# A change to a kernel

A Trainium2 kernel in raw Bass. Each change is traced through the code before it is run; then its result is given, and at the end why.

## The inputs

From the reference program:

~~~python
kernel_name = 'mk_metaformer_d2_conv_nhwc256_r4_c0e1d2'
~~~

The reference program's inputs, by name, type and shape:

~~~text
x: float32 [32, 16, 16, 64]
L0_conv_w1: float32 [3, 3, 64, 64]
L0_conv_b1: float32 [64]
L0_conv_w2: float32 [3, 3, 64, 64]
L0_conv_b2: float32 [64]
L0_ffn_router_w: float32 [8, 64]
L0_ffn_w1: float32 [8, 64, 64]
L0_ffn_b1: float32 [8, 64]
L0_ffn_w2: float32 [8, 64, 64]
L0_ffn_b2: float32 [8, 64]
L1_conv_Wd: float32 [8, 64, 64]
L1_conv_Wc: float32 [64, 512]
L1_conv_bc: float32 [64]
L1_ffn_Wr: float32 [64, 8]
L1_ffn_br: float32 [8]
L1_ffn_W1: float32 [8, 64, 64]
L1_ffn_b1: float32 [8, 64]
L1_ffn_g1: float32 [8, 64]
L1_ffn_be1: float32 [8, 64]
L1_ffn_m1: float32 [8, 64]
L1_ffn_v1: float32 [8, 64]
L1_ffn_W2: float32 [8, 64, 64]
L1_ffn_b2: float32 [8, 64]
L1_ffn_g2: float32 [8, 64]
L1_ffn_be2: float32 [8, 64]
L1_ffn_m2: float32 [8, 64]
L1_ffn_v2: float32 [8, 64]
L1_ffn_Wo: float32 [8, 64, 64]
L1_ffn_bo: float32 [8, 64]
~~~

## The kernel

This version passes the check below. Parts that the changes do not touch are left out, as marked.

~~~python
from contextlib import ExitStack
import concourse.bass as bass
from concourse import mybir
ALU = mybir.AluOpType
ACT = mybir.ActivationFunctionType
AX = mybir.AxisListType
F32 = mybir.dt.float32
F32R = mybir.dt.float32r
P = 128
B, H, W, C = 32, 16, 16, 64
E = 8
T = 4
# ... lines 13 to 15 left out
NB = NP // 2
T2 = 2 * T
NG = 4
GP = NP // NG
# ... lines 20 to 33 left out
def wait(eng, sem, value):
    if isinstance(value, int) and value <= 0:
        return
    eng.wait_ge(sem, value)
def rep(ap, axis, n):
    shape = list(ap.shape)
    shape[axis] = n
    return ap.broadcast_to(shape)
def metaformer_kernel(nc, a, out):
    ctx = ExitStack()
    with ctx:
        def sb(name, shape, dt=F32):
            return ctx.enter_context(nc.sbuf_tensor(name, shape, dt))
# ... lines 47 to 67 left out
        rank = sb("rank", [P, T2 * E])
        neg_half = sb("neg_half", [P, 16])
        pos_half = sb("pos_half", [P, 16])
        eps_vec = sb("eps_vec", [P, 2 * T2])
# ... lines 72 to 78 left out
        b2m = sb("b2m", [T2 * E, T2, C])
# ... lines 80 to 109 left out
        root = sb("root", [P, NP])
        Ac = sb("Ac", [P, NP, C])
        YZ = sb("YZ", [P, NP, 2, C])
        Zd = sb("Zd", [P, NP, P])
        Td = sb("Td", [P, NP, P])
        u_sum = sb("u_sum", [P, NP])
        u_own = sb("u_own", [P, NP, 2])
        z_own = sb("z_own", [P, NP, 2])
        yv = sb("yv", [C, 4, NP, 2])
        g1 = sb("g1", [C, NP * 2])
        g2 = sb("g2", [C, NP, 2])
        gsig = sb("gsig", [P, NP])
        gspread = sb("gspread", [P, NP, C])
        xc = sb("xc", [P, T2, C])
        xnb = sb("xnb", [P, 2, T2, C])
        xs = sb("xs", [P, 3, CH])
        scaled = sb("scaled", [P, 2, 2, 2, 2 * P])
        yTs = sb("yTs", [P, CH])
        yTf = sb("yTf", [P, 2, 2 * P])
        one1 = sb("one1", [P, T2 * E])
        m12 = sb("m12", [P, 6, T2])
        tmp, raw1, one2, diff = (bank[7][:, T2 * E * n:T2 * E * (n + 1)] for n in range(4, 8))
        both = sb("both", [P, T2 * E])
        cw = sb("cw", [P, T2 * E])
        cT = sb("cT", [T2 * E, 2, P])
        c_dram = nc.dram_tensor("c_dram", [NB, 2, E, CH], F32)
# ... lines 136 to 143 stand in the diff
        ln_sq = [Td_flat[:, 4 * P + T2 * (C + 1) * st:4 * P + T2 * (C + 1) * (st + 1)].rearrange("p (t c) -> p t c", c=C + 1)
                 for st in range(2)]
        fsum = sb("fsum", [P, T2, C])
        feat = Td_flat[:, 13 * P:15 * P].rearrange("p (j n) -> p j n", n=C)
        featT = Td[0:C, 0:4, :].rearrange("p i n -> p (i n)")
        fl = sb("fl", [P, 4, T, E])
        fm = sb("fm", [P, 4, T])
        whl = sb("whl", [P, T, 2, E], F32R)
        wT = sb("wT", [2 * E, T * P], F32R)
        wspread = YZ[:, :, :, :].rearrange("p (k i) t c -> p k (i t c)", k=KP).rearrange("p k (u t n) -> p k u t n", u=2, t=T)
        b2sel = sb("b2sel", [P, KP, 2, E])
        u16 = sb("u16", [2 * E, C])
        ctab = sb("ctab", [P, T * C])
        S = sem
        x_in = [S(f"x_in{g}") for g in range(NG)]
        x_first = [S(f"x_first{half}") for half in range(2)]
        w_gate, w_moe, w_conv, w_ffn, w_vec = S("w_gate"), S("w_moe"), S("w_conv"), S("w_ffn"), S("w_vec")
        consts, consts_v, zeroed = S("consts"), S("consts_v"), S("zeroed")
        vecs_ready, cols_ready = S("vecs_ready"), S("cols_ready")
        neg_shift_dup = S("neg_shift_dup")
        w_hi, router_ready, f2_scaled, b2_sel, diag_zero = (S(n) for n in ("w_hi", "router_ready", "f2_scaled", "b2_sel", "diag_zero"))
        own_zero = S("own_zero")
        bn_step, bn_pow, s2_spread = S("bn_step"), S("bn_pow"), S("s2_spread")
        conv_wT, conv_wTs, conv_v, conv_vs = S("conv_wT"), S("conv_wTs"), S("conv_v"), S("conv_vs")
        tok_stats_taken = S("tok_stats_taken")
        tok_mean_var = S("tok_mean_var")
# ... lines 170 to 213 left out
        moe_var_eps = S("moe_var_eps")
        moe_rstd_ready = S("moe_rstd_ready")
        moe_centred = S("moe_centred")
        moe_normed = S("moe_normed")
        moe_residual = S("moe_residual")
        tok_T = S("tok_T")
        tok_T_copied = S("tok_T_copied")
        logits_done = S("logits_done")
        route_step = S("route_step")
        route_tanh = S("route_tanh")
        c_T = S("c_T")
        bias_in = S("bias_in")
        c_copied = S("c_copied")
        c_written = S("c_written")
        c_spread = [S(f"c_spread{k}") for k in range(KP)]
        hidden_done = S("hidden_done")
        hidden_gelu = S("hidden_gelu")
        hidden_scaled = S("hidden_scaled")
        second_done = S("second_done")
        moe_y_copied = S("moe_y_copied")
        moe_y_back = S("moe_y_back")
        moe_added = S("moe_added")
        ln_summed = [S(f"ln_summed{st}") for st in range(2)]
        ln_centred = [S(f"ln_centred{st}") for st in range(2)]
        ln_squared = [S(f"ln_squared{st}") for st in range(2)]
        ln_var_ready = [S(f"ln_var_ready{st}") for st in range(2)]
# ... lines 240 to 245 stand in the diff
        conv_copied = S("conv_copied")
        mix_back_done = S("mix_back_done")
        mix_added = S("mix_added")
        ffn_T = S("ffn_T")
        ffn_T_copied = S("ffn_T_copied")
        batch_sum = S("batch_sum")
        rt_tensor = S("rt_tensor")
        rt_logits = S("rt_logits")
        rt_vector = S("rt_vector")
        rt_scalar = S("rt_scalar")
        rt_exp_table = S("rt_exp_table")
        rt_spread = S("rt_spread")
        rt_copied_vector = S("rt_copied_vector")
        rt_copied_scalar = S("rt_copied_scalar")
        const_added = S("const_added")
        layer1_done = S("layer1_done")
        layer1_relu = S("layer1_relu")
        layer2_done = S("layer2_done")
        layer2_scaled = S("layer2_scaled")
        layer3_done = S("layer3_done")
        ffn_y_copied = S("ffn_y_copied")
        ffn_y_back = S("ffn_y_back")
        ffn_added = S("ffn_added")
        stored = S("stored")
        x_dram = a["x"].rearrange("b h w c -> (b h w c)").rearrange("(i p n) -> p i n", p=P, n=T * C)
        o_dram = out.rearrange("b h w c -> (b h w c)").rearrange("(i p n) -> p i n", p=P, n=T * C)
        def blk(t, b):
            return t[:, bass.ds(2 * b, 2), :].rearrange("p i (t c) -> p (i t) c", c=C)
        STEPS = 2 * ROUNDS
        def ns_group(n):
            return 2 * (n // STEPS) + n % 2
        def ns_last(n):
            return n % STEPS >= STEPS - 2
        def z_moves(n):
            return sum(not ns_last(m) for m in range(n))
        GRAM_BANK, Y0_BANK = (0, 1, 6, 6), (2, 3, 6, 6)
        HP = NP // 2
        COL_ZU, COL_W, COL_C1, COL_C2 = 0, 2 * NP, 4 * NP, 6 * NP
        COL_VECS = 8 * NP
        def halves(j):
# ... lines 286 to 291 stand in the diff
            for half in range(2):
                first = slice(GP // 2 * half, GP // 2 * (half + 1))
                sp.dma_start(x[:, first, :], x_dram[:, first, :]).then_inc(x_first[half], 16)
            for g in range(1, NG):
                sp.dma_start(x[:, GP * g:GP * (g + 1), :], x_dram[:, GP * g:GP * (g + 1), :]).then_inc(x_in[g], 16)
            sp.dma_start(gw1[:, :], a["L0_conv_w1"][1, 1]).then_inc(w_gate, 16)
            sp.dma_start(gw2[:, :], a["L0_conv_w2"][1, 1]).then_inc(w_gate, 16)
            sp.wait_ge(zeroed, 2)
            for name in VECS:
                sp.dma_start(vec_rows[ROW[name]:ROW[name] + KP, :],
                             a[name].rearrange("(k two) h -> k (two h)", two=2)).then_inc(w_vec, 16)
            for half in range(2):
                s = slice(C * half, C * (half + 1))
                sp.dma_start(vec_rows[ROW_GB1:ROW_GB1 + 1, s], a["L0_conv_b1"].rearrange("(a c) -> a c", a=1)).then_inc(w_vec, 16)
                sp.dma_start(vec_rows[ROW_GB2:ROW_GB2 + 1, s], a["L0_conv_b2"].rearrange("(a c) -> a c", a=1)).then_inc(w_vec, 16)
                sp.dma_start(vec_rows[ROW_ROUTER:ROW_B1, s], a["L0_ffn_router_w"]).then_inc(w_vec, 16)
                sp.dma_start(vec_rows[ROW_B1:NROWS, s], a["L0_ffn_b1"]).then_inc(w_vec, 16)
                sp.dma_start(vec_rows[ROW_BC:ROW_BC + 1, s], a["L1_conv_bc"].rearrange("(a c) -> a c", a=1)).then_inc(w_vec, 16)
            for half in range(2):
                s = slice(C * half, C * (half + 1))
                sp.dma_start(w1f[s, :].rearrange("p (e h) -> p e h", e=E), a["L0_ffn_w1"].rearrange("e c h -> c e h")).then_inc(w_moe, 16)
                sp.dma_start(w2[s, :, :], a["L0_ffn_w2"].rearrange("e h c -> h e c")).then_inc(w_moe, 16)
                sp.dma_start(wd[s, :, :], a["L1_conv_Wd"].rearrange("(k two) c e -> two c k e", two=2)[half]).then_inc(w_conv, 16)
            for th in range(2):
                for it in range(T):
                    first = T * E * th + it
                    sp.dma_start(b2m[first:first + T * (E - 1) + 1:T, T * th + it, :], a["L0_ffn_b2"]).then_inc(w_moe, 16)
            sp.dma_start(wc[:, :, :], a["L1_conv_Wc"].rearrange("o (d e) -> o d e", d=8)).then_inc(w_conv, 16)
            for half in range(2):
                s = slice(C * half, C * (half + 1))
# ... lines 322 to 328 left out
            sp.dma_start(br[:, :], rep(a["L1_ffn_br"].rearrange("(a e) -> a e", a=1), 0, P)).then_inc(w_ffn, 16)
            for b in range(NB):
# ... lines 331 to 333 left out
                for k in range(KP):
                    wait(sp, hidden_scaled, KP * (b - 2) + k + 1)
                    wait(sp, c_spread[k], 32 * b)
                    for th in range(2):
                        sp.dma_start(spread[b % 2][halves(th), 2 * k:2 * k + 2, :, :].rearrange("p e i n -> p (e i n)"),
                                     rep(c_dram.ap()[b, th, 2 * k:2 * k + 2].rearrange("(a e) n -> a (e n)", a=1), 0, C)).then_inc(c_spread[k], 16)
# ... lines 340 to 345 left out
        def pair_of(product, n):
            if product == "layer1":
                at = 2 * n - 1 + max(0, (n - 3) // 4) if n else 0
            elif product == "layer2":
                at = 2 * n + 2 + max(0, (n - 2) // 4)
            else:
                at = 9 * n + 13
            return pair[(3, 1, 0)[at % 3]]
        @block.gpsimd
        def _(pool):
            g = nc.gpsimd
            g.memset(neg_half[:, :], -0.5).then_inc(consts, 1)
            g.memset(pos_half[:, :], 0.5).then_inc(consts, 1)
            g.memset(eps_vec[:, 0:T2], EPS_C).then_inc(consts, 1)
            g.memset(eps_vec[:, T2:2 * T2], EPS_T).then_inc(consts, 1)
# ... lines 361 to 380 left out
            for tile, value, step in ((two_ident, 1.0, (0, -C)), (two_ident15, 1.5, (0, -C)), (half_mean, 1.0 / B, (0, -C, C))):
                for base in step:
# ... lines 383 to 390 left out
            def tok_rstd(gr):
                pool.wait_ge(tok_mean_var, gr + 1)
                wait(pool, tok_rstd_ready, gr)
                g.tensor_scalar(veps[:, :], mv2[:, gr % 2, :, 1], EPS_C, None, ALU.add).then_inc(tok_var_eps, 1)
                pool.wait_ge(tok_var_eps, gr + 1)
                wait(pool, tok_normed, gr)
                g.tensor_tensor(rstd[:, :], veps[:, :], neg_half[:, :], ALU.pow).then_inc(tok_rstd_ready, 1)
            def centre_rows(gr):
# ... lines 399 to 401 left out
                g.tensor_tensor(xcc[gr % 2][:, :, :], xn[:, GP * gr:GP * (gr + 1), :],
                                rep(rmean[:, gr % 2, :].rearrange("p (n o) -> p n o", o=1), 2, M), ALU.subtract).then_inc(rows_centred, 1)
# ... lines 404 to 414 left out
            g.tensor_tensor(root[:, :], trm[:, :], pos_half[:, :], ALU.pow).then_inc(root_trace, 1)
# ... lines 416 to 421 left out
            for i, n in enumerate("12"):
                g.tensor_scalar(bn_t[:, 2 * i, :], col("L1_ffn_v" + n), EPS_BN, None, ALU.add).then_inc(bn_step, 1)
            for i in range(2):
                pool.wait_ge(bn_step, i + 1)
                g.tensor_tensor(bn_t[:, 2 * i + 1, :], bn_t[:, 2 * i, :], neg_half[:, 0:KP], ALU.pow).then_inc(bn_pow, 1)
            for i, (n, bn) in enumerate((("1", bn1), ("2", bn2))):
                pool.wait_ge(bn_pow, i + 1)
                k = 2 + 4 * i
                g.tensor_tensor(bn[:, 0, :], bn_t[:, 2 * i + 1, :], col("L1_ffn_g" + n), ALU.mult).then_inc(bn_step, 1)
                g.tensor_tensor(bn_t[:, 2 * i, :], col("L1_ffn_b" + n), col("L1_ffn_m" + n), ALU.subtract).then_inc(bn_step, 1)
                pool.wait_ge(bn_step, k + 2)
                g.tensor_tensor(bn_t[:, 2 * i + 1, :], bn_t[:, 2 * i, :], bn[:, 0, :], ALU.mult).then_inc(bn_step, 1)
                pool.wait_ge(bn_step, k + 3)
                g.tensor_tensor(bn[:, 1, :], bn_t[:, 2 * i + 1, :], col("L1_ffn_be" + n), ALU.add).then_inc(bn_step, 1)
            pool.wait_ge(bn_step, 10)
            g.tensor_scalar(bn2[:, 2, :], bn2[:, 1, :], -1.0, None, ALU.mult).then_inc(bn_step, 1)
            def moe_x1(b):
# ... lines 439 to 442 left out
                gb = rep(gate[:, 2 * b:2 * b + 2, :].rearrange("p i (o c) -> p i o c", o=1), 2, T)
                g.tensor_tensor(gx, gx, gb, ALU.mult).then_inc(gated, 1)
                pool.wait_ge(gated, b)
                g.tensor_tensor(blk(x, b), blk(x, b), blk(xn, b), ALU.add).then_inc(x1_ready, 1)
            def moe_rstd(b):
# ... lines 448 to 451 left out
                g.tensor_scalar(veps[:, 0:T2], mv[:, 0:T2, 1], EPS_T, None, ALU.add).then_inc(moe_var_eps, 1)
                pool.wait_ge(moe_var_eps, b + 1)
                wait(pool, moe_normed, b)
                g.tensor_tensor(rstd[:, 0:T2], veps[:, 0:T2], neg_half[:, 0:T2], ALU.pow).then_inc(moe_rstd_ready, 1)
            def moe_sub(b):
# ... lines 457 to 459 left out
                g.tensor_tensor(xc[:, :, :], blk(x, b), rep(mv[:, 0:T2, 0].rearrange("p (n o) -> p n o", o=1), 2, C),
                                ALU.subtract).then_inc(moe_centred, 1)
            def moe_mult(b):
# ... lines 463 to 468 left out
                g.tensor_tensor(xnb[:, b % 2].rearrange("p (t i) c -> p t i c", i=2), xc[:, :, :].rearrange("p (i t) c -> p t i c", i=2),
                                rep(rstd[:, 0:T2].rearrange("p (i t o) -> p t i o", i=2, o=1), 3, C), ALU.mult).then_inc(moe_normed, 1)
            def moe_resid(b):
                if b >= NB:
                    return
                pool.wait_ge(moe_normed, b + 1)
                xb = blk(x, b).rearrange("p (i t) c -> p t i c", i=2)
                g.tensor_tensor(xb, xb, xnb[:, b % 2].rearrange("p (t i) c -> p t i c", i=2), ALU.add).then_inc(moe_residual, 1)
            moe_x1(1)
            moe_rstd(0)
            moe_x1(2)
            moe_rstd(1)
            moe_resid(0)
            moe_x1(3)
            moe_rstd(2)
            moe_sub(2)
            moe_mult(2)
            moe_resid(1)
            moe_x1(4)
            moe_rstd(3)
            moe_sub(3)
            moe_mult(3)
            moe_resid(2)
            for b in range(NB):
                moe_x1(b + 5)
                moe_resid(b + 3)
                moe_rstd(b + 4)
                moe_sub(b + 4)
                moe_mult(b + 4)
# ... lines 498 to 509 stand in the diff
                    g.tensor_tensor(fsum[:, :, :], fsum[:, :, :], ln_x[:, 1, b % 2], ALU.add).then_inc(batch_sum, 1)
            for st in range(2):
                g.memset(ln_sq[st][:, :, C:C + 1], EPS_T if st else EPS_C).then_inc(ln_eps, 1)
# ... lines 513 to 525 stand in the diff
                g.tensor_tensor(x[:, bass.ds(2 * b, 2), :], x[:, bass.ds(2 * b, 2), :], ct, ALU.add).then_inc(const_added, 1)
        @block.vector
        def _(dve):
            v = nc.vector
            def over(col, n, c=C):
                return rep(col.rearrange("p (n o) -> p n o", o=1), 2, c)
            v.memset(z_own[:, :, :], 0.0).then_inc(own_zero, 1)
            v.memset(b2sel[:, :, :, :], 0.0).then_inc(own_zero, 1)
            def tok_stats(gr):
                dve.wait_ge(x_in[gr] if gr else x_first[0], 16)
                xg = x[:, GP * gr:GP * (gr + 1), :].rearrange("p i (t c) -> p (i t) c", c=C)
                wait(dve, tok_mean_var, gr)
                for t in range(16):
                    if gr == 0 and t == 8:
                        dve.wait_ge(x_first[1], 16)
                    last = v.bn_stats(stats[:, t, :], xg[:, t, :])
                last.then_inc(tok_stats_taken, 1)
                dve.wait_ge(tok_stats_taken, gr + 1)
                wait(dve, tok_var_eps, gr - 1)
                wait(dve, tok_centred, gr - 1)
                for t in range(16):
                    last = v.bn_aggr(mv2[:, gr % 2, t, :], stats[:, t, :])
                last.then_inc(tok_mean_var, 1)
            def tok_sub(gr):
                xg = x[:, GP * gr:GP * (gr + 1), :].rearrange("p i (t c) -> p (i t) c", c=C)
                ng = xn[:, GP * gr:GP * (gr + 1), :].rearrange("p i (t c) -> p (i t) c", c=C)
                dve.wait_ge(tok_mean_var, gr + 1)
                v.tensor_tensor(ng, xg, over(mv2[:, gr % 2, :, 0], 16), ALU.subtract).then_inc(tok_centred, 1)
            def tok_mult(gr):
# ... lines 555 to 557 left out
                v.tensor_tensor(ng, ng, over(rstd[:, :], 16), ALU.mult).then_inc(tok_normed, 1)
                dve.wait_ge(tok_normed, gr + 1)
                wait(dve, row_mean, gr)
                v.tensor_reduce(rsum[:, :], xn[:, GP * gr:GP * (gr + 1), :], AX.X, ALU.add).then_inc(row_sum, 1)
                dve.wait_ge(row_sum, gr + 1)
                wait(dve, rows_centred, gr - 1)
                v.tensor_scalar(rmean[:, gr % 2, :], rsum[:, :], 1.0 / M, None, ALU.mult).then_inc(row_mean, 1)
            def cov(gr):
                dve.wait_ge(trace_done, gr + 1)
                gs = slice(GP * gr, GP * (gr + 1))
                v.reciprocal(rtrace[:, gs], bank[7][:, gs]).then_inc(trace_read, 1)
                v.tensor_scalar(trm[:, gs], bank[7][:, gs], 1.0 / M, None, ALU.mult).then_inc(trace_all if gr == NG - 1 else trace_read, 1)
                dve.wait_ge(trace_read, 2 * gr + 1)
                dve.wait_ge(gram_done, gr + 1)
                for j in range(2):
                    gram = bank[GRAM_BANK[gr]][halves(j), :].rearrange("p (i n) -> p i n", n=P)[:, :, halves(j)]
                    last = v.tensor_tensor(Ac[halves(j), gs, :], gram, over(rtrace[halves(j), gs], GP), ALU.mult)
                last.then_inc(A_ready, 1)
                dve.wait_ge(A_ready, gr + 1)
                v.scalar_tensor_tensor(out=YZ[:, gs, 1, :], in0=Ac[:, gs, :], scalar=-0.5, in1=rep(two_ident15[:, :].rearrange("p (o n) -> p o n", o=1), 1, GP),
                                       op0=ALU.mult, op1=ALU.add).then_inc(Z0_ready, 1)
# ... lines 579 to 584 left out
            def row_sums(gr):
                gs = slice(GP * gr, GP * (gr + 1))
                dve.wait_ge(ns_YZ_copied, STEPS * (gr // 2) + STEPS - 1 + gr % 2)
                v.tensor_reduce(u_sum[:, gs], YZ[:, gs, 0, :], AX.X, ALU.add).then_inc(u_summed, 1)
                dve.wait_ge(u_summed, gr + 1)
                own = rep(same_img[:, 0:P:C].rearrange("p (o n) -> p o n", o=1), 1, GP)
                v.tensor_tensor(u_own[:, gs, :], over(u_sum[:, gs], GP, 2), own, ALU.mult).then_inc(u_split, 1)
# ... lines 592 to 598 left out
            def moe_aggr(b):
                dve.wait_ge(moe_slot_stats, T2 * (b + 1))
                wait(dve, moe_var_eps, b)
                wait(dve, moe_centred, b)
                for t in range(T2):
                    last = v.bn_aggr(mv[:, t, :], stats[:, t, :])
                last.then_inc(moe_mean_var, 1)
            def moe_stats(b):
                for t in range(T2):
                    moe_stat(b, t)
                moe_aggr(b)
            def moe_sub(b):
                dve.wait_ge(moe_mean_var, b + 1)
                wait(dve, moe_normed, b)
                v.tensor_tensor(xc[:, :, :], blk(x, b), over(mv[:, 0:T2, 0], T2), ALU.subtract).then_inc(moe_centred, 1)
            def moe_mult(b):
# ... lines 615 to 619 left out
                v.tensor_tensor(xnb[:, u].rearrange("p (t i) c -> p t i c", i=2), xc[:, :, :].rearrange("p (i t) c -> p t i c", i=2),
                                rep(rstd[:, 0:T2].rearrange("p (i t o) -> p t i o", i=2, o=1), 3, C), ALU.mult).then_inc(moe_normed, 1)
            ROUTE = 16
            def route(b, part, ahead=NB):
                base = ROUTE * b
                lg = bank[7][:, 0:T2 * E]
                mx = lambda i: m12[:, i, :]
                by_e = lambda flat: flat.rearrange("p (h e r) -> p h r e", h=2, e=E)
                bc = lambda col: rep(col.rearrange("p (h r o) -> p h r o", h=2, o=1), 3, E)
                TT = v.tensor_tensor
                def step(n, after):
                    dve.wait_ge(route_step, base + after)
                if part == 0:
                    dve.wait_ge(logits_done, b + 1)
                    v.tensor_reduce(mx(0), by_e(lg), AX.X, ALU.max).then_inc(route_step, 1)
                    moe_stat(ahead, 0)
                    step(2, 1)
                    TT(by_e(raw1), by_e(lg), bc(mx(0)), ALU.is_equal).then_inc(route_step, 1)
                    moe_stat(ahead, 1)
                    step(3, 2)
                    TT(raw1, raw1, rank[:, :], ALU.mult).then_inc(route_step, 1)
                    moe_stat(ahead, 2)
                    step(4, 3)
                    v.tensor_reduce(mx(2), by_e(raw1), AX.X, ALU.max).then_inc(route_step, 1)
                    moe_stat(ahead, 3)
                    step(5, 4)
                    TT(by_e(one1[:, :]), by_e(raw1), bc(mx(2)), ALU.is_equal).then_inc(route_step, 1)
                    moe_stat(ahead, 4)
                    step(6, 5)
                    v.scalar_tensor_tensor(out=tmp, in0=one1[:, :], scalar=-3.0e38, in1=lg, op0=ALU.mult, op1=ALU.add).then_inc(route_step, 1)
                    moe_stat(ahead, 5)
                    step(7, 6)
                    v.tensor_reduce(mx(1), by_e(tmp), AX.X, ALU.max).then_inc(route_step, 1)
                    step(8, 7)
# ... lines 654 to 656 left out
                if part == 1:
                    step(10, 9)
                    TT(one2, one2, rank[:, :], ALU.mult).then_inc(route_step, 1)
                    moe_stat(ahead, 6)
                    step(11, 10)
                    v.tensor_reduce(mx(3), by_e(one2), AX.X, ALU.max).then_inc(route_step, 1)
                    moe_stat(ahead, 7)
                    step(12, 11)
                    TT(by_e(one2), by_e(one2), bc(mx(3)), ALU.is_equal).then_inc(route_step, 1)
                    step(13, 12)
                    TT(diff, one2, one1[:, :], ALU.subtract).then_inc(route_step, 1)
                    TT(both[:, :], one1[:, :], one2, ALU.add).then_inc(route_step, 1)
                if part == 2:
                    dve.wait_ge(route_tanh, b + 1)
                    step(15, 14)
                    TT(by_e(diff), by_e(diff), bc(mx(5)), ALU.mult).then_inc(route_step, 1)
                    step(16, 15)
                    wait(dve, c_T, b)
                    TT(cw[:, :], diff, both[:, :], ALU.add).then_inc(route_step, 1)
            def moe_add(b):
                dve.wait_ge(moe_y_back, b + 1)
                dve.wait_ge(moe_residual, b + 1)
                xb = x[:, 2 * b:2 * b + 2, :].rearrange("p i n -> p (i n)")
                v.tensor_tensor(xb, xb, bank[7 if b == NB - 1 else 6], ALU.add).then_inc(moe_added, 1)
            def moe_scale(b, k):
                N = KP * b + k
                dve.wait_ge(c_spread[k], 32 * (b + 1))
                dve.wait_ge(hidden_gelu, 2 * N + 2)
                wait(dve, second_done, N - 1)
                v.tensor_tensor(scaled[:, N % 2].rearrange("p u i n -> p i u n"),
                                pair[N % 2][:, :, :].rearrange("p i (u n) -> p i u n", u=2),
                                spread[b % 2][:, 2 * k:2 * k + 2, :, :].rearrange("p u i n -> p i u n"), ALU.mult).then_inc(hidden_scaled, 1)
            def ln_start(st, b):
                if st:
                    dve.wait_ge(mix_added, b + 1)
                else:
                    dve.wait_ge(moe_added, b + 1)
                v.tensor_reduce(ln_sum[:, st, b % 2, :], blk(x, b), AX.X, ALU.add).then_inc(ln_summed[st], 1)
                dve.wait_ge(ln_summed[st], b + 1)
                wait(dve, ln_squared[st], b - 1)
                wait(dve, ln_normed[st], b - 1)
                v.scalar_tensor_tensor(out=ln_c[:, st, b % 2], in0=over(ln_sum[:, st, b % 2, :], T2), scalar=-1.0 / C, in1=blk(x, b),
                                       op0=ALU.mult, op1=ALU.add).then_inc(ln_centred[st], 1)
# ... lines 700 to 712 stand in the diff
                dve.wait_ge(mix_back_done, b + 1)
                xb = x[:, 2 * b:2 * b + 2, :].rearrange("p i n -> p (i n)")
                v.tensor_tensor(xb, xb, bank[7], ALU.add).then_inc(mix_added, 1)
            def ns_t(n):
                gr = ns_group(n)
                dve.wait_ge(ns_ZY, n + 1)
                for j in range(2):
                    p = bank[gr % 2][halves(j), 0:GP * C].rearrange("p (i c) -> p i c", c=C)
                    i15 = rep(two_ident15[halves(j), :].rearrange("p (o n) -> p o n", o=1), 1, GP)
                    last = v.scalar_tensor_tensor(out=on_diag(Td, gr, j), in0=p, scalar=-0.5, in1=i15, op0=ALU.mult, op1=ALU.add)
                last.then_inc(ns_T_ready, 1)
            def y_terms(h):
                hs = slice(HP * h, HP * (h + 1))
                dve.wait_ge(u_summed, 2 * h + 2)
                for j in range(2):
                    v.tensor_scalar(yv[:, 1, hs, j], u_sum[halves(j), hs], 1.5 / C, None, ALU.mult).then_inc(y_terms_ready, 1)
                dve.wait_ge(root_trace, 1)
                for j in range(2):
                    v.tensor_copy(yv[:, 0, hs, j], root[halves(j), hs]).then_inc(y_terms_ready, 1)
            def z_columns(h):
                hs = slice(HP * h, HP * (h + 1))
                dve.wait_ge(zu_done, h + 1)
                for j in range(2):
                    c0 = COL_ZU + 2 * HP * h + j
                    v.tensor_copy(z_own[halves(j), hs, j], bank[4][0:C, c0:c0 + 2 * HP - 1:2]).then_inc(zu_split, 1)
            def y_final(h):
                cs_ = slice(2 * HP * h, 2 * HP * (h + 1))
# ... lines 740 to 742 left out
                v.scalar_tensor_tensor(out=yf[:, 2, cs_], in0=bank[4][0:C, COL_W + 2 * HP * h:COL_W + 2 * HP * (h + 1)],
                                       scalar=-0.5 / C, in1=yf[:, 1, cs_], op0=ALU.mult, op1=ALU.add).then_inc(y_ready, 1)
                dve.wait_ge(y_ready, 2 * h + 1)
                v.tensor_tensor(yf[:, 3, cs_], yf[:, 2, cs_], yf[:, 0, cs_], ALU.mult).then_inc(y_ready, 1)
            def gate_rows(h):
                hs = slice(HP * h, HP * (h + 1))
                dve.wait_ge(conv2_tanh, h + 1)
                for j in range(2):
                    v.tensor_scalar(gsig[halves(j), hs], g2[:, hs, j], 0.5, 0.5, ALU.mult, ALU.add).then_inc(gate_rows_ready, 1)
                dve.wait_ge(gate_rows_ready, 3 * h + 2)
                v.tensor_tensor(gspread[:, hs, :], over(gsig[:, hs], HP), rep(two_ident[:, :].rearrange("p (o c) -> p o c", o=1), 1, HP),
                                ALU.mult).then_inc(gate_rows_ready, 1)
# ... lines 755 to 785 left out
            v.tensor_scalar(half_gb2[:, :], cols[0:C, ROW_GB2:ROW_GB2 + 1], 0.5, None, ALU.mult).then_inc(cols_ready, 1)
# ... lines 787 to 803 left out
            for half in range(2):
                flat = b2sel[halves(half), :, :, :].rearrange("p k s e -> p (k s e)")
                step = 2 * E + 2
                for part in range(2):
                    first = E * part + half
                    v.tensor_copy(flat[:, first:first + (KP - 1) * step + 1:step], bn2[halves(half), 1, :]).then_inc(b2_sel, 1)
# ... lines 810 to 814 left out
            gb = rep(gate[:, 0:2, :].rearrange("p i (o c) -> p i o c", o=1), 2, T)
            v.tensor_tensor(gx, gx, gb, ALU.mult).then_inc(first_x1, 1)
            dve.wait_ge(first_x1, 1)
            v.tensor_tensor(blk(x, 0), blk(x, 0), blk(xn, 0), ALU.add).then_inc(first_x1, 1)
# ... lines 819 to 825 left out
            for j in range(2):
                s2 = bank[6][halves(j), :].rearrange("p (k n) -> p k n", n=P)[:, :, halves(j)]
                v.tensor_tensor(f2[halves(j), :, :], f2[halves(j), :, :], s2, ALU.mult).then_inc(f2_scaled, 1)
# ... lines 829 to 849 left out
                if b == NB - 2:
                    ln_start(0, 0)
                moe_scale(b, 2)
                if b:
                    moe_add(b - 1)
                if b + 2 < NB:
                    route(b + 2, 0, b + 4)
                moe_scale(b, 3)
                if b + 2 < NB:
                    route(b + 2, 1, b + 4)
                if b + 4 < NB:
                    moe_aggr(b + 4)
            b = NB - 1
            moe_scale(b, 0)
            ln_vars(0, 0)
            moe_scale(b, 1)
            ln_start(0, 1)
            ln_mult(0, 0)
            moe_scale(b, 2)
            moe_add(b - 1)
            ln_vars(0, 1)
            moe_scale(b, 3)
            ln_start(0, 2)
            ln_mult(0, 1)
            moe_add(b)
            ln_vars(0, 2)
# ... lines 876 to 881 stand in the diff
                    mix_add(b - 1)
                    ln_start(1, b - 1)
                if b + 3 < NB:
# ... lines 885 to 890 stand in the diff
            dve.wait_ge(rt_tensor, 1)
            rstep(R_U16, v.tensor_tensor(u16[:, :], bank[4][0:2 * E, 0:C], bo[:, :], ALU.add))
            dve.wait_ge(rt_tensor, 2)
            rstep(R_FEAT, v.tensor_copy(feat[:, :, :].rearrange("p t c -> p (t c)"), bank[0][:, 0:T * C]))
            dve.wait_ge(rt_tensor, 3)
            rstep(R_FEATT, v.tensor_copy(featT[:, :], bank[1][0:C, :]))
            dve.wait_ge(rt_logits, 1)
            brb = rep(br[:, :].rearrange("p (o e) -> p o e", o=1), 1, T)
            rstep(R_LOG, v.tensor_tensor(fl[:, 0], bank[0][:, 0:T * E].rearrange("p (t e) -> p t e", t=T), brb, ALU.add))
            dve.wait_ge(rt_vector, R_LOG)
            rstep(R_MAX, v.tensor_reduce(fm[:, 0, :], fl[:, 0], AX.X, ALU.max))
            dve.wait_ge(rt_vector, R_MAX)
            rstep(R_SUB, v.tensor_tensor(fl[:, 1], fl[:, 0], over(fm[:, 0, :], T, E), ALU.subtract))
            dve.wait_ge(rt_scalar, 1)
            rstep(R_SUM, v.tensor_reduce(fm[:, 1, :], fl[:, 2], AX.X, ALU.add))
            dve.wait_ge(rt_vector, R_SUM)
            rstep(R_REC, v.reciprocal(fm[:, 2, :], fm[:, 1, :]))
            dve.wait_ge(rt_vector, R_REC)
            rstep(R_W, v.tensor_tensor(fl[:, 3], fl[:, 2], over(fm[:, 2, :], T, E), ALU.mult))
            dve.wait_ge(rt_vector, R_W)
            rstep(R_WH, v.tensor_copy(whl[:, :, 0, :], fl[:, 3]))
            dve.wait_ge(rt_vector, R_WH)
            rstep(R_WL, v.tensor_tensor(whl[:, :, 1, :], fl[:, 3], whl[:, :, 0, :].bitcast(F32), ALU.subtract))
            def spread_in(k):
                dve.wait_ge(rt_spread, k + 1)
                v.tensor_copy(wspread[:, k].rearrange("p u t n -> p (u t n)"), bank[4][:, :]).then_inc(rt_copied_vector, 1)
            def ffn_scale(n):
# ... lines 918 to 924 left out
                for u in range(2):
                    h = pair_of("layer2", n)[:, u, :].rearrange("p (j n) -> p j n", j=2)
                    w = rep(wspread[:, k, u].rearrange("p (o t) n -> p o (t n)", o=1), 1, 2)
                    v.scalar_tensor_tensor(out=hid2[:, n % 2, u, :].rearrange("p (j n) -> p j n", j=2), in0=h,
                                           scalar=neg_shift2[:, k, u:u + 1], in1=w, op0=ALU.max, op1=ALU.mult).then_inc(layer2_scaled, 1)
            def ffn_add(b):
# ... lines 931 to 933 left out
                v.tensor_tensor(xb, xb, pair_of("back", b)[:, 0, :], ALU.add).then_inc(ffn_added, 1)
# ... lines 935 to 946 left out
        def _(act_e):
# ... lines 948 to 974 left out
            def gate_relu(h):
                cs_ = slice(2 * HP * h, 2 * HP * (h + 1))
# ... lines 977 to 979 left out
            def gate_tanh(h):
                cs_ = slice(2 * HP * h, 2 * HP * (h + 1))
# ... lines 982 to 1024 left out
            ns_copy(11)
            def evac_x(b):
                act_e.wait_ge(tok_T, b + 1)
                wait(act_e, hidden_done, KP * (b - 2))
                s.activation(xs[:, b % 3, :], bank[6], ACT.Copy).then_inc(tok_T_copied, 1)
            def tanh(b):
                act_e.wait_ge(route_step, 16 * b + 8)
                wait(act_e, route_step, 16 * (b - 1) + 15)
                s.activation(m12[:, 5, :], m12[:, 4, :], ACT.Tanh, scale=0.5).then_inc(route_tanh, 1)
            def c_copy(b):
                act_e.wait_ge(c_T, b + 1)
                wait(act_e, c_written, 16 * (b - 1))
                wait(act_e, second_done, KP * (b - 2) + 1)
                s.activation(cT[:, b % 2, :], bank[7][0:T2 * E, P:2 * P], ACT.Copy, scale=0.5).then_inc(c_copied, 1)
            def evac_y(b):
                act_e.wait_ge(second_done, KP * (b + 1))
                wait(act_e, moe_y_back, b)
                s.activation(yTs[:, :].rearrange("p (h n) -> p h n", h=2), pair[2][:, :, 0:2 * P], ACT.Copy).then_inc(moe_y_copied, 1)
            def gelu(b, k):
                N = KP * b + k
                act_e.wait_ge(hidden_done, N + 1)
                for u in range(2):
                    h = pair[N % 2][:, :, 2 * P * u:2 * P * (u + 1)]
                    e = ROW_B1 + 2 * k + u
                    s.activation(h, h, ACT.Gelu, bias=cols[:, e:e + 1]).then_inc(hidden_gelu, 1)
            def ln_square(st, b):
# ... lines 1051 to 1056 stand in the diff
                src = bank[6][:, :].rearrange("p (t i r w) -> p i r w t", t=T, i=2, r=H)
                for j in range(2):
                    dst = xp[:, b % 2, 1:H + 1, j, 1:W + 1].rearrange("p r (w t) -> p r w t", t=T)
                    last = s.activation(dst, src[:, j], ACT.Copy)
                last.then_inc(mix_padded, 1)
            def mix_bias(b):
                act_e.wait_ge(conv_done, b + 1)
                wait(act_e, mix_back_done, b - 1)
                for i in range(2):
                    src = pair[2 * (b % 2)][:, i, 0:2 * P].rearrange("p (r j q u) -> p u j r q", r=H, j=2, u=2)
                    for u in range(2):
                        last = s.activation(cvs[:, b % 2, i, u, :].rearrange("p (j r q) -> p j r q", j=2, r=H), src[:, u], ACT.Identity,
                                            bias=cols[:, ROW_BC:ROW_BC + 1])
                last.then_inc(conv_copied, 1)
            def ffn_in(b):
                act_e.wait_ge(ffn_T, b + 1)
                s.activation(xs_ffn[:, b, :], bank[2 + b % 2][:, :], ACT.Copy).then_inc(ffn_T_copied, 1)
            act_e.wait_ge(conv_v, 1)
            s.activation(vconv[:, :, :], bank[7][:, :].rearrange("p (d o) -> p d o", d=8), ACT.Copy).then_inc(conv_vs, 1)
            gate_relu(1)
            gate_tanh(1)
            evac_x(0)
            evac_x(1)
            gate_out(1)
            tanh(0)
            c_copy(0)
            for b in range(NB):
                gelu(b, 0)
                if b == 0:
                    tanh(1)
                if b + 2 < NB:
                    evac_x(b + 2)
                if b == NB - 1:
                    ln_square(0, 0)
                gelu(b, 1)
                if b:
                    evac_y(b - 1)
                if b + 1 < NB:
                    c_copy(b + 1)
                gelu(b, 2)
                if b == NB - 1:
                    ln_square(0, 1)
                gelu(b, 3)
                if b + 2 < NB:
                    tanh(b + 2)
            act_e.wait_ge(consts_v, 1)
            mix_pad(0)
            evac_y(NB - 1)
            ln_square(0, 2)
# ... lines 1106 to 1118 stand in the diff
            def first_relu(n):
                k = n % KP
                act_e.wait_ge(layer1_done, n + 1)
                wait(act_e, layer2_done, n - 1)
                s.activation(hid1[:, n % 2, :, :], pair_of("layer1", n)[:, :, :], ACT.Relu, scale=bn1[:, 0, k:k + 1],
                             bias=bn1[:, 1, k:k + 1]).then_inc(layer1_relu, 1)
            def evac_f(b):
                act_e.wait_ge(layer3_done, KP * (b + 1))
                wait(act_e, ffn_y_back, b)
                s.activation(yTf[:, :, :], pair[2][:, :, 0:2 * P], ACT.Copy).then_inc(ffn_y_copied, 1)
            act_e.wait_ge(bn_step, 11)
            first_relu(0)
            act_e.wait_ge(rt_vector, R_SUB)
            s.activation(fl[:, 2], fl[:, 1], ACT.Exp).then_inc(rt_scalar, 1)
            first_relu(1)
            act_e.wait_ge(rt_tensor, 4)
            s.activation(wT[:, :], bank[1][0:2 * E, :], ACT.Copy).then_inc(rt_scalar, 1)
            for i in range(2):
                act_e.wait_ge(rt_spread, 2 * i + 2)
                s.activation(wspread[:, 2 * i + 1].rearrange("p u t n -> p (u t n)"), bank[5][:, :], ACT.Copy).then_inc(rt_copied_scalar, 1)
            for n in range(2, KP * NB):
                first_relu(n)
                if n > KP and n % KP == 1:
                    evac_f(n // KP - 1)
            evac_f(NB - 1)
        @block.tensor
        def _(pe):
# ... lines 1146 to 1157 left out
            def gram(gr):
# ... lines 1159 to 1161 left out
                for i in range(GP):
                    cs_ = slice(P * i, P * (i + 1))
# ... lines 1164 to 1207 left out
            def gate_conv2(h):
                cs_ = slice(2 * HP * h, 2 * HP * (h + 1))
# ... lines 1210 to 1272 left out
            for k in range(KP):
                last = t.transpose(bank[6][:, P * k:P * (k + 1)], rep(bn2[:, 0, k:k + 1], 1, P), ident[:, :])
# ... lines 1275 to 1289 left out
            def moe_logits(b):
                pe.wait_ge(tok_T_copied, b + 1)
                wait(pe, c_copied, b)
                o = bank[7][:, 0:T2 * E].rearrange("p (h e i u) -> p h u i e", h=2, e=E, i=2)
# ... lines 1294 to 1296 left out
            def moe_c(b):
                pe.wait_ge(route_step, 16 * (b + 1))
                t.transpose(bank[7][0:T2 * E, P:2 * P], cw[:, :], ident[:, :]).then_inc(c_T, 1)
# ... lines 1300 to 1343 left out
            def mix_x(b):
                pe.wait_ge(ln_normed[0], b + 1)
# ... lines 1346 to 1351 left out
            def ffn_x(b):
                if b < NB - 1:
                    pe.wait_ge(ln_normed[1], b + 1)
# ... lines 1355 to 1438 left out
            def ffn1(n):
# ... lines 1440 to 1444 left out
                elif n > KP and k == 3:
# ... lines 1446 to 1484 left out
            pe.wait_ge(batch_sum, NB - 2)
            for q in range(2):
                t.matmul(bank[0][:, 0:T * C], half_mean[:, :], fsum[:, q:T2:2, :],
                         start=(q == 0), stop=False)
            for b in (NB - 2, NB - 1):
                if b == NB - 1:
                    pe.wait_ge(ln_last_normed, 1)
                else:
                    pe.wait_ge(ln_normed[1], b + 1)
                for q in range(2):
                    last = t.matmul(bank[0][:, 0:T * C], half_mean[:, :], ln_x[:, 1, b % 2, q:T2:2, :],
# ... lines 1496 to 1514 left out
            def weights_out(k):
                for u in range(2):
                    one = rep(sel[0:2 * E, k, C * u:C * u + 1], 1, P)
# ... lines 1518 to 1569 left out
~~~

## The check

Each version is built for the chip and then run in the instruction-level simulator with its race detector on. The run must end, and the outputs must be finite and agree with the reference within bounds. A version can fail by a data race, a semaphore race, a deadlock, NaN or inf, wrong values, a read of memory that it has not written, or a refusal by the build. The simulator fills memory that was never written with NaN and refuses most reads of bytes that still belong to an earlier tile. The race detector takes semaphore waits and drains, with what follows from them, as order. Queue order serves between TensorE's matmuls and transposes, except in the row-tile case below; on another engine it does not order a compute instruction's write after an earlier compute instruction's read, whatever the distance. It also counts as data races, when nothing orders them, two engines on one PSUM bank and 32-partition quadrant, reads included; two matmuls from different row tiles of one tiling mode into one bank and quadrant; and two Pool instructions in which different Q7 cores both read or both write the same 16 partitions, the cores being counted from each operand's start partition. A wait on an engine's compute instruction covers its earlier compute instructions. Most reads of SBUF or PSUM bytes last written under another tensor's name are refused, padding included.

## Change 1, to the kernel above

~~~diff
--- before.py
+++ after.py
@@ -136,8 +136,8 @@
         xp = sb("xp", [P, 2, PADH, 2, PADW])
         cvs = sb("cvs", [P, 2, 2, 2, P])
         ln_sum = sb("ln_sum", [P, 2, 2, T2])
-        ln_var = sb("ln_var", [P, 2, 2, T2])
-        ln_rstd = sb("ln_rstd", [P, 2, 2, T2])
+        ln_var, ln_std, ln_inv, ln_half, ln_mean_std, ln_rstd = (
+            sb(name, [P, 2, 2 * T2]) for name in ("ln_var", "ln_std", "ln_inv", "ln_half", "ln_mean_std", "ln_rstd"))
         ln_c = Zd[:, :, :].rearrange("p (s v i) (u c) -> p s v (i u) c", s=2, v=2, c=C)
         ln_x = YZ[:, :, :, :].rearrange("p (s v i) t c -> p s v (i t) c", s=2, v=2)
         Td_flat = Td[:, :, :].rearrange("p i n -> p (i n)")
@@ -240,6 +240,8 @@
         ln_rstd_ready = [S(f"ln_rstd_ready{st}") for st in range(2)]
         ln_normed = [S(f"ln_normed{st}") for st in range(2)]
         ln_last_normed, ln_eps = S("ln_last_normed"), S("ln_eps")
+        ln_std_ready, ln_inv_ready, ln_half_ready, ln_mean_std_ready, ln_rstd_both = (
+            S(n) for n in ("ln_std_ready", "ln_inv_ready", "ln_half_ready", "ln_mean_std_ready", "ln_rstd_both"))
         mix_T = S("mix_T")
         mix_padded = S("mix_padded")
         conv_done = S("conv_done")
@@ -286,6 +288,11 @@
             return slice(C * j, C * (j + 1))
         def on_diag(t, gr, j):
             return t[halves(j), GP * gr:GP * (gr + 1), halves(j)]
+        def ln_slots(st, b):
+            return b % 2, slice(T2 * st, T2 * (st + 1))
+        def ln_both(step):
+            first, last = (0 if step + 3 < NB else 1), (2 if step >= 1 else 1)
+            return (step + 1) % 2, slice(T2 * first, T2 * last)
         block = ctx.enter_context(nc.Block())
         @block.sync
         def _(sp):
@@ -498,12 +505,14 @@
             def ln_scale(st, b):
                 pool.wait_ge(ln_var_ready[st], b + 1)
                 wait(pool, ln_normed[st], b - 1)
-                g.tensor_tensor(ln_rstd[:, st, b % 2, :], ln_var[:, st, b % 2, :], neg_half[:, 0:T2], ALU.pow).then_inc(ln_rstd_ready[st], 1)
+                u, at = ln_slots(st, b)
+                g.tensor_tensor(ln_rstd[:, u, at], ln_var[:, u, at], neg_half[:, 0:T2], ALU.pow).then_inc(ln_rstd_ready[st], 1)
             def ffn_normed(b):
-                pool.wait_ge(ln_rstd_ready[1], b + 1)
+                pool.wait_ge(ln_rstd_both, b + 2)
                 wait(pool, ffn_T, b - 1)
+                u, at = ln_slots(1, b)
                 xc_ = ln_c[:, 1, b % 2].rearrange("p (i t) c -> p t i c", i=2)
-                rs_ = rep(ln_rstd[:, 1, b % 2, :].rearrange("p (i t o) -> p t i o", i=2, o=1), 3, C)
+                rs_ = rep(ln_rstd[:, u, at].rearrange("p (i t o) -> p t i o", i=2, o=1), 3, C)
                 g.tensor_tensor(ln_x[:, 1, b % 2].rearrange("p (t i) c -> p t i c", i=2), xc_, rs_, ALU.mult).then_inc(ln_normed[1], 1)
                 if b < NB - 2:
                     pool.wait_ge(ln_normed[1], b + 1)
@@ -513,13 +522,8 @@
             ln_scale(0, 0)
             ln_scale(0, 1)
             ln_scale(0, 2)
-            for b in range(NB + 1):
-                if b + 3 < NB:
-                    ln_scale(0, b + 3)
-                if b >= 1:
-                    ln_scale(1, b - 1)
-                if 1 <= b < NB:
-                    ffn_normed(b - 1)
+            for b in range(NB - 1):
+                ffn_normed(b)
             pool.wait_ge(rt_vector, R_CTAB)
             ct = rep(ctab[:, :].rearrange("p (o n) -> p o n", o=1), 1, 2)
             with g.Fori(0, NB) as b:
@@ -700,13 +704,38 @@
             def ln_vars(st, b):
                 dve.wait_ge(ln_squared[st], b + 1)
                 dve.wait_ge(ln_eps, st + 1)
-                wait(dve, ln_rstd_ready[st], b - 1)
-                v.tensor_reduce(ln_var[:, st, b % 2, :], ln_sq[st], AX.X, ALU.add).then_inc(ln_var_ready[st], 1)
+                if st == 0 and b in (2, 3, 4):
+                    dve.wait_ge(ln_rstd_ready[0], b - 1)
+                wait(dve, ln_rstd_both, b - 4 if st == 0 else b)
+                u, at = ln_slots(st, b)
+                v.tensor_reduce(ln_var[:, u, at], ln_sq[st], AX.X, ALU.add).then_inc(ln_var_ready[st], 1)
+            def ln_chain(step):
+                u, at = ln_both(step)
+                dve.wait_ge(ln_std_ready, step + 1)
+                v.reciprocal(ln_inv[:, u, at], ln_std[:, u, at]).then_inc(ln_inv_ready, 1)
+                dve.wait_ge(ln_inv_ready, step + 1)
+                v.scalar_tensor_tensor(out=ln_half[:, u, at], in0=ln_var[:, u, at], scalar=0.5, in1=ln_inv[:, u, at],
+                                       op0=ALU.mult, op1=ALU.mult).then_inc(ln_half_ready, 1)
+                dve.wait_ge(ln_half_ready, step + 1)
+                v.scalar_tensor_tensor(out=ln_mean_std[:, u, at], in0=ln_std[:, u, at], scalar=0.5, in1=ln_half[:, u, at],
+                                       op0=ALU.mult, op1=ALU.add).then_inc(ln_mean_std_ready, 1)
+                dve.wait_ge(ln_mean_std_ready, step + 1)
+                if step + 3 < NB:
+                    dve.wait_ge(ln_normed[0], step + 2)
+                wait(dve, ln_normed[1], step - 2)
+                v.reciprocal(ln_rstd[:, u, at], ln_mean_std[:, u, at]).then_inc(ln_rstd_both, 1)
             def ln_mult(st, b):
-                dve.wait_ge(ln_rstd_ready[st], b + 1)
+                if st:
+                    dve.wait_ge(ln_rstd_both, b + 2)
+                    dve.wait_ge(batch_sum, b - 1)
+                elif b < 3:
+                    dve.wait_ge(ln_rstd_ready[0], b + 1)
+                else:
+                    dve.wait_ge(ln_rstd_both, b - 2)
                 wait(dve, ffn_T if st else mix_T, b - 1)
+                u, at = ln_slots(st, b)
                 xc_ = ln_c[:, st, b % 2].rearrange("p (i t) c -> p t i c", i=2)
-                rs_ = rep(ln_rstd[:, st, b % 2, :].rearrange("p (i t o) -> p t i o", i=2, o=1), 3, C)
+                rs_ = rep(ln_rstd[:, u, at].rearrange("p (i t o) -> p t i o", i=2, o=1), 3, C)
                 v.tensor_tensor(ln_x[:, st, b % 2].rearrange("p (t i) c -> p t i c", i=2), xc_, rs_,
                                 ALU.mult).then_inc(ln_last_normed if st else ln_normed[0], 1)
             def mix_add(b):
@@ -876,6 +905,8 @@
             for b in range(NB + 1):
                 if b + 3 < NB:
                     ln_start(0, b + 3)
+                if b >= 1:
+                    ln_chain(b - 1)
                 if b + 2 < NB:
                     ln_mult(0, b + 2)
                 if 1 <= b <= NB:
@@ -885,6 +916,7 @@
                     ln_vars(0, b + 3)
                 if 1 <= b <= NB:
                     ln_vars(1, b - 1)
+            ln_chain(NB)
             ln_mult(1, NB - 1)
             def rstep(n, ins):
                 ins.then_inc(rt_vector, 1)
@@ -1051,6 +1083,14 @@
                 act_e.wait_ge(ln_centred[st], b + 1)
                 wait(act_e, ln_var_ready[st], b)
                 s.activation(ln_sq[st][:, :, 0:C], ln_c[:, st, b % 2], ACT.Square, scale=0.125).then_inc(ln_squared[st], 1)
+            def ln_root(step):
+                if step + 3 < NB:
+                    act_e.wait_ge(ln_var_ready[0], step + 4)
+                if step >= 1:
+                    act_e.wait_ge(ln_var_ready[1], step)
+                wait(act_e, ln_mean_std_ready, step - 1)
+                u, at = ln_both(step)
+                s.activation(ln_std[:, u, at], ln_var[:, u, at], ACT.Sqrt).then_inc(ln_std_ready, 1)
             def mix_pad(b):
                 act_e.wait_ge(mix_T, b + 1)
                 wait(act_e, conv_done, b - 1)
@@ -1106,13 +1146,15 @@
             for b in range(NB + 3):
                 if b + 1 < NB:
                     mix_pad(b + 1)
+                if 1 <= b < NB + 2:
+                    ln_root(b - 1)
                 if b + 3 < NB:
                     ln_square(0, b + 3)
                 if b < NB:
                     mix_bias(b)
                 if 1 <= b < NB + 1:
                     ln_square(1, b - 1)
-                if b == NB - 1:
+                if b == NB + 1:
                     s.activation(fm[:, 3, :], neg_half[:, 0:T], ACT.Exp).then_inc(rt_exp_table, 1)
                 if b >= 3:
                     ffn_in(b - 3)
~~~

### Trace

1. Hunks in order.
 - SBUF: `ln_var` and `ln_rstd` become [P, 2, 16]; `ln_std`, `ln_inv`, `ln_half`, `ln_mean_std` are new. That is six tiles of 128 B per partition against two, +512 B.
 - Five new semaphores.
 - `ln_slots` and `ln_both` are index helpers.
 - Pool: `ln_scale` is kept for (0,0..2) only; `ffn_normed` waits on `ln_rstd_both`; the loop shrinks to `ffn_normed(0..6)`.
 - DVE: `ln_vars` gets new waits, `ln_chain` is new, `ln_mult` gets new waits, and calls are added in the loop and after it.
 - ACT: `ln_root` is new, and the `Exp` table warm-up moves from trip 7 to trip 9.

2. Indices. NP=16, so NB=8 and T2=8. `ln_slots(0,b)` is row b%2, columns 0:8; `ln_slots(1,b)` is row b%2, columns 8:16. `ln_both(s)` has row (s+1)%2. It starts at column 0 for s ≤ 4 and ends at 16 for s ≥ 1. Step 0 covers (0,3) in row 1, cols 0:8. Step 4 covers (0,7) and (1,3), both row 1. Step 5 covers (1,4), row 0, cols 8:16. Step 8 covers (1,7), row 1. Since (s+3)%2 = (s-1)%2 = (s+1)%2, rows agree. Every b ≥ 3 of stage 0 and every b of stage 1 is covered once.

3. Are the chain operands written first? `ln_root(s)` waits `ln_var_ready[0] >= s+4` for s ≤ 4, which is `ln_vars(0,s+3)`, and `ln_var_ready[1] >= s`, which is `ln_vars(1,s-1)`. Both fill exactly the bytes read. Each DVE step waits on the semaphore of the step before, so the same-engine read-after-write that the Trainium skill's VectorE page warns of is waited for. Operands are all fp32 SBUF on partitions 0:128, so start quadrants match. `Sqrt` is an ordinary ACT function.

4. Arithmetic: std≈sqrt(var), inv=1/std, half=0.5·var/std, mean_std=0.5·std+half. This is a Newton step for sqrt, and its reciprocal is the rstd. `ln_sq` still adds eps through column C, so the value matches the old `pow(-0.5)`.

5. Does a write in the chain meet an unfinished read two steps back?
 - `ln_std`: the root waits `ln_mean_std_ready >= s-1`, set by chain(s-2) after both reads of it.
 - `ln_inv` and `ln_half`: their readers' semaphores were waited for inside chain(s-2).
 - `ln_mean_std`: its reader is the last `v.reciprocal`, and chain(s) has no wait of its own on `ln_rstd_both`. In DVE trip s, `ln_vars(1,s-1)` has `wait(dve, ln_rstd_both, b)` with b=s-1, which covers chain(s-2). For s=8, trip 8's `ln_vars(1,7)` waits 7, covering chain(6). That closes it.

6. `ln_var` overwrite. `ln_vars(0,2)`, (0,3), (0,4) wait `ln_rstd_ready[0]` at 1, 2, 3, the Pool reads of b-2. `ln_vars(0,5)` replaces (0,3), read by root(0) and chain(0); it waits `ln_rstd_both >= 1`. (0,7) replaces (0,5), chain(2), and waits 3. `ln_vars(1,b)` replaces (1,b-2), read by chain(b-1), and waits b. All match.

7. `ln_rstd` overwrite. chain(0) replaces Pool's (0,1) value; it waits `ln_normed[0] >= 2`, i.e. `ln_mult(0,1)`, itself after the Pool write. chain(4) waits 6, which is `ln_mult(0,5)`. Stage 1: chain(s) replaces (1,s-3) and waits `ln_normed[1] >= s-2`, which is `ffn_normed(s-3)`. For s=8 this is 6, `ffn_normed(5)`.

8. Consumers. `ln_mult(0,3)` waits `ln_rstd_both >= 1`; `ln_mult(0,7)` waits 5, chain(4), issued just before it in trip 5. `ffn_normed(b)` waits b+2, chain(b+1), the right step. `ln_mult(1,7)` waits 9, and chain(8) gives the ninth increment.

9. The removed Pool `ln_scale(1,b)` used to be waited on by Pool itself, covering earlier Pool work. Is the read of `ln_x[:, 1, b%2]` by the `fsum` add of b-2 still ordered before `ffn_normed(b)` writes it? `ffn_normed(b-1)` contains `pool.wait_ge(ln_normed[1], b)` for b-1 ≤ 5. Its multiply is issued after the add of b-2, so the wait covers that add, up to b=6. The `fsum` add chain is covered by the same waits. For b=7 the writer is DVE, and the add of b=5 read row 1: `dve.wait_ge(batch_sum, b - 1)` asks for 6, and adds 0..5 give exactly 6. The old ordering through Pool is thus replaced.

10. Later reuse of `YZ` as `wspread`: it follows `rt_spread` from PE, and PE waited `batch_sum` 6, `ln_normed[1]` and `ln_last_normed`. Pool's final x additions wait `R_CTAB`, after every DVE read here.

11. Deadlock, DVE against ACT.
 - Trip 1: ACT `ln_root(0)` needs `ln_vars(0,3)`, DVE trip 0, needing `ln_square(0,3)`, ACT trip 0. DVE chain(0) then runs, `ln_mult(0,3)` follows.
 - Trip 4: root(3) needs `ln_vars(0,6)` and `ln_vars(1,2)`, both DVE trip 3, whose squares are ACT trip 3. ACT `mix_pad(5)` comes before root(3) and needs `ln_mult(0,5)`, DVE trip 3.
 - Trip 8: root(7) needs `ln_vars(1,6)`, DVE trip 7. Trip 9: root(8) needs `ln_vars(1,7)`, DVE trip 8, whose square is ACT trip 8.
 No cycle between these two.

12. With Pool: `ln_start(1,j)` in trip j+1 waits `ln_normed[1] >= j-1`, i.e. `ffn_normed(j-2)`, needing chain(j-1), issued in trip j. Fine. `ffn_in(b-3)` in ACT trip b needs chain(b-2) and root(b-2), from ACT trip b-1. Fine.

13. With PE: `ffn_x(j)` now depends on root(j+1), which ACT issues after `mix_pad(j+3)`. PE must therefore issue `mix_x(j+3)` and the convolution j+1 before `ffn_x(j)`. The PE loop order is left out. ACT takes `ffn_in(j)` in trip j+3, after `mix_pad(j+4)`, which suits this order but does not prove it.

14. The moved `Exp` only writes `fm[:, 3, :]`; any waiter on `rt_exp_table` is left out. It still precedes the `fl` Exp. `ln_rstd_ready[1]` is no longer incremented, and no printed line waits on it. Semaphore ownership: each new one has one incrementing engine. The 512 B growth is small and the total cannot be formed.

15. Weighing: no fault is found. The riskiest new access is `ln_mult(1,7)` writing `ln_x[:, 1, 1]` while Pool sums batch 5, closed by the `batch_sum` wait for 6; next is the `ln_mean_std` rewrite, closed by `ln_vars(1, ...)`. The remaining doubt is a deadlock through the unseen PE order. A pass is expected.

Verdict before the run: it passes the check (chance of passing: 84 in 100).

### Result

The version passed the check. It also gave the right result on a Trainium2 chip.

## Why change 1 passed

A near version failed with a data race:

~~~text
RaceCondition: Single-core race (core 0)
WRITE(YZ) without proper synchronization with prior op READ(YZ) which is Pool instruction #135, but this WRITE is only synchronized with Pool instructions through #134.
Prior Instruction I-564 :  PL TensorTensor wait:S[ln_normed1]>=6 out=[dt.float32@fsum_set:[[512, 128], [1, 512]]] in=[dt.float32@fsum_set:[[512, 128], [1, 512]], dt.float32@YZ_set+1536:[[2048, 128], [1, 512]]] op=AluOpType.add  update:S[batch_sum]++1
[cut]
~~~

From that version to this one:

~~~diff
--- before.py
+++ after.py
@@ -728,4 +728,5 @@
                 if st:
                     dve.wait_ge(ln_rstd_both, b + 2)
+                    dve.wait_ge(batch_sum, b - 1)
                 elif b < 3:
                     dve.wait_ge(ln_rstd_ready[0], b + 1)
~~~

The place most easily broken is `ln_mult(1, NB - 1)`, where DVE writes batch 7's `ln_x[:, 1, 1]` in `YZ`. Pool's `fsum` add for batch 5 reads the same bytes.

In the kernel before the change, `ln_mult` waited `ln_rstd_ready[1]` at 8. Pool raised it in `ln_scale(1, 7)`, issued after that add. By the check's rule, a wait on an engine's compute instruction covers its earlier compute instructions, so the add was covered.

The change moves this work to DVE, and that cover goes. `ln_rstd_both` is raised by DVE. The wait in `ln_chain(8)`, `wait(dve, ln_normed[1], step - 2)`, asks for 6, which is batch 5's multiply and not the add after it.

The message shows this: ordered through Pool #134, racing with #135, an add that waits `S[ln_normed1]>=6`, reads `YZ_set+1536` and increments `batch_sum`. Offset 1536 is slot 12 of 128 elements, which is stage 1, row 1. The message does not name the write; it is very likely this `ln_mult`. The two versions differ only in `dve.wait_ge(batch_sum, b - 1)`. With b = 7 it asks for 6, reached when that add completes.

The two-row reuse of the new tiles also closes on printed waits. The version also gave the right result on the chip.

The trace in hindsight. The forecast was right. Step 9 decided it: it followed the removed Pool `ln_scale(1, b)` to the `fsum` reads and found `batch_sum` at 6 covering batches 0 to 5. Recounted: +512 B, `ln_rstd_both` reaching 9, and `ln_normed[0]` at 6 for `ln_chain(4)`. Step 13 rested on left-out PE lines, and step 14 on unseen waiters of `rt_exp_table`. The pass settles both: the PE order does not deadlock, and moving the `Exp` does no harm.

To carry over. When a step moves from one engine to another, list every earlier instruction of the old engine that waits on its semaphore also covered, and check that each buffer reuse behind it has a wait reaching the last reader, not only the multiply before that reader.
